# Interleaving the second half of the shared-expert up projections with the routed-expert loop, through PSUM bank 5

A Trainium2 kernel in raw Bass, reviewed for correctness before it was run.

## The reference

~~~python
import numpy as np
import jax
import jax.numpy as jnp
def _softmax(x, axis=-1):
    return jax.nn.softmax(x, axis=axis)
def _gelu(x):
    return jax.nn.gelu(x, approximate=True)
def _silu(x):
    return jax.nn.silu(x)
def _sigmoid(x):
    return jax.nn.sigmoid(x)
def _layernorm(x, axis=-1, eps=1e-05):
    m = jnp.mean(x, axis=axis, keepdims=True)
    v = jnp.var(x, axis=axis, keepdims=True)
    return (x - m) / jnp.sqrt(v + eps)
def _scatter_add(tgt, idx, src, axis=0):
    return tgt.at[idx].add(src)
def _segment_sum(src, seg, n):
    return jax.ops.segment_sum(src, seg, n)
kernel_name = 'mk_hybrid_d1_jaxref_r8_ce396a'
def setup_inputs(seed: int=0):
    np.random.seed(seed)
    _w = jnp.asarray
    def _L0_attn_a_setup():
        import math
        import jax, jax.numpy as jnp
        import numpy as np
        H, KV, D = (16, 4, 128)
        HID = 256
        ROPE_BASE = 1000000.0
        EPS = 1e-06
        def _layernorm(x, w, b):
            mu = jnp.mean(x, axis=-1, keepdims=True)
            xc = x - mu
            var = jnp.mean(xc * xc, axis=-1, keepdims=True)
            return xc * jax.lax.rsqrt(var + EPS) * w + b
        def _rope(x, cos, sin):
            xr, xi = (x[..., 0::2], x[..., 1::2])
            c, s = (cos[None, None], sin[None, None])
            out = jnp.stack([xr * c - xi * s, xr * s + xi * c], axis=-1)
            return out.reshape(x.shape)
        key = jax.random.key(seed)
        ks = jax.random.split(key, 3)
        B, S = (2, 256)
        s = 0.02
        return {'x': jax.random.normal(ks[0], (B, S, HID), jnp.float32), 'w_qkv': jax.random.normal(ks[1], (2 * H * D + 2 * KV * D, HID), jnp.float32) * s, 'w_o': jax.random.normal(ks[2], (HID, H * D), jnp.float32) * s, 'q_norm_w': jnp.ones((D,), jnp.float32), 'q_norm_b': jnp.zeros((D,), jnp.float32), 'k_norm_w': jnp.ones((D,), jnp.float32), 'k_norm_b': jnp.zeros((D,), jnp.float32)}
    _L0_attn_a_in = _L0_attn_a_setup()
    def _L0_attn_b_setup():
        import jax, jax.numpy as jnp
        import numpy as np
        B, T, HID = (2, 256, 256)
        H, HKV = (16, 4)
        D = HID // H
        G = H // HKV
        ROPE_BASE = 1000000.0
        DTYPE = jnp.bfloat16
        def rotate_half(x):
            half = x.shape[-1] // 2
            return jnp.concatenate([-x[..., half:], x[..., :half]], axis=-1)
        key = jax.random.key(seed)
        ks = jax.random.split(key, 8)
        s = 0.02
        return {'x': jax.random.normal(ks[0], (B, T, HID), dtype=DTYPE), 'Wq': (jax.random.normal(ks[1], (HID, H * D), dtype=jnp.float32) * s).astype(DTYPE), 'bq': jnp.zeros((H * D,), dtype=DTYPE), 'Wk': (jax.random.normal(ks[2], (HID, HKV * D), dtype=jnp.float32) * s).astype(DTYPE), 'bk': jnp.zeros((HKV * D,), dtype=DTYPE), 'Wv': (jax.random.normal(ks[3], (HID, HKV * D), dtype=jnp.float32) * s).astype(DTYPE), 'bv': jnp.zeros((HKV * D,), dtype=DTYPE), 'Wo': (jax.random.normal(ks[4], (H * D, HID), dtype=jnp.float32) * s).astype(DTYPE)}
    _L0_attn_b_in = _L0_attn_b_setup()
    def _L0_ffn_setup():
        import jax, jax.numpy as jnp
        import numpy as np
        B, T, D = (1, 256, 256)
        E, K, F = (64, 4, 64)
        S, SF = (2, 64 * 4)
        CAP = 32
        def _moe_forward(x, router_w, router_bias, gate_w, up_w, down_w, sh_gate_w, sh_up_w, sh_down_w):
            b, t, d = x.shape
            flat = x.reshape(b * t, d)
            N = flat.shape[0]
            logits = flat @ router_w.T
            scores = jax.nn.softmax(logits, axis=-1)
            _, topk_idx = jax.lax.top_k(logits + router_bias, K)
            topk_w = jnp.take_along_axis(scores, topk_idx, axis=-1)
            topk_w = topk_w / topk_w.sum(axis=-1, keepdims=True)
            P = N * K
            e_flat = topk_idx.reshape(-1)
            t_flat = jnp.repeat(jnp.arange(N), K)
            w_flat = topk_w.reshape(-1)
            order = jnp.argsort(e_flat)
            e_s, t_s, w_s = (e_flat[order], t_flat[order], w_flat[order])
            counts = jnp.bincount(e_s, length=E)
            starts = jnp.concatenate([jnp.zeros((1,), counts.dtype), jnp.cumsum(counts)[:-1]])
            pos = jnp.arange(P) - starts[e_s]
            slot = jnp.where(pos < CAP, pos, CAP)
            tok_table = jnp.zeros((E, CAP + 1), jnp.int32).at[e_s, slot].set(t_s)[:, :CAP]
            w_table = jnp.zeros((E, CAP + 1), w_s.dtype).at[e_s, slot].set(w_s)[:, :CAP]
            xg = flat[tok_table]
            g = jnp.einsum('ecd,efd->ecf', xg, gate_w)
            u = jnp.einsum('ecd,efd->ecf', xg, up_w)
            y = jnp.einsum('ecf,edf->ecd', jax.nn.silu(g) * u, down_w)
            out = jnp.zeros_like(flat).at[tok_table.reshape(-1)].add((y * w_table[..., None]).reshape(-1, d))
            sg = jnp.einsum('nd,sfd->nsf', flat, sh_gate_w)
            su = jnp.einsum('nd,sfd->nsf', flat, sh_up_w)
            out = out + jnp.einsum('nsf,sdf->nd', jax.nn.silu(sg) * su, sh_down_w)
            return out.reshape(b, t, d)
        key = jax.random.key(seed)
        ks = jax.random.split(key, 9)
        s = 0.02
        return {'x': jax.random.normal(ks[0], (B, T, D), jnp.float32), 'router_w': jax.random.normal(ks[1], (E, D), jnp.float32) * s, 'router_bias': jnp.zeros((E,), jnp.float32), 'gate_w': jax.random.normal(ks[2], (E, F, D), jnp.float32) * s, 'up_w': jax.random.normal(ks[3], (E, F, D), jnp.float32) * s, 'down_w': jax.random.normal(ks[4], (E, D, F), jnp.float32) * s, 'sh_gate_w': jax.random.normal(ks[5], (S, SF, D), jnp.float32) * s, 'sh_up_w': jax.random.normal(ks[6], (S, SF, D), jnp.float32) * s, 'sh_down_w': jax.random.normal(ks[7], (S, D, SF), jnp.float32) * s}
    _L0_ffn_in = _L0_ffn_setup()
    _d = {'L0_attn_a_x': _L0_attn_a_in['x'], 'L0_attn_a_w_qkv': _L0_attn_a_in['w_qkv'], 'L0_attn_a_w_o': _L0_attn_a_in['w_o'], 'L0_attn_a_q_norm_w': _L0_attn_a_in['q_norm_w'], 'L0_attn_a_q_norm_b': _L0_attn_a_in['q_norm_b'], 'L0_attn_a_k_norm_w': _L0_attn_a_in['k_norm_w'], 'L0_attn_a_k_norm_b': _L0_attn_a_in['k_norm_b'], 'L0_attn_b_Wq': _L0_attn_b_in['Wq'], 'L0_attn_b_bq': _L0_attn_b_in['bq'], 'L0_attn_b_Wk': _L0_attn_b_in['Wk'], 'L0_attn_b_bk': _L0_attn_b_in['bk'], 'L0_attn_b_Wv': _L0_attn_b_in['Wv'], 'L0_attn_b_bv': _L0_attn_b_in['bv'], 'L0_attn_b_Wo': _L0_attn_b_in['Wo'], 'L0_ffn_router_w': _L0_ffn_in['router_w'], 'L0_ffn_router_bias': _L0_ffn_in['router_bias'], 'L0_ffn_gate_w': _L0_ffn_in['gate_w'], 'L0_ffn_up_w': _L0_ffn_in['up_w'], 'L0_ffn_down_w': _L0_ffn_in['down_w'], 'L0_ffn_sh_gate_w': _L0_ffn_in['sh_gate_w'], 'L0_ffn_sh_up_w': _L0_ffn_in['sh_up_w'], 'L0_ffn_sh_down_w': _L0_ffn_in['sh_down_w']}
    _x0 = _d['L0_attn_a_x']
    _d['L0_attn_a_x'] = jax.random.normal(jax.random.fold_in(jax.random.key(seed), 1), (2, 512, 256), dtype=_x0.dtype)
    del _x0
    return _d
def reference(L0_attn_a_x, L0_attn_a_w_qkv, L0_attn_a_w_o, L0_attn_a_q_norm_w, L0_attn_a_q_norm_b, L0_attn_a_k_norm_w, L0_attn_a_k_norm_b, L0_attn_b_Wq, L0_attn_b_bq, L0_attn_b_Wk, L0_attn_b_bk, L0_attn_b_Wv, L0_attn_b_bv, L0_attn_b_Wo, L0_ffn_router_w, L0_ffn_router_bias, L0_ffn_gate_w, L0_ffn_up_w, L0_ffn_down_w, L0_ffn_sh_gate_w, L0_ffn_sh_up_w, L0_ffn_sh_down_w):
    def _L0_attn_a_ref(x, w_qkv, w_o, q_norm_w, q_norm_b, k_norm_w, k_norm_b):
        import math
        import jax, jax.numpy as jnp
        import numpy as np
        H, KV, D = (16, 4, 128)
        HID = 256
        ROPE_BASE = 1000000.0
        EPS = 1e-06
        def _layernorm(x, w, b):
            mu = jnp.mean(x, axis=-1, keepdims=True)
            xc = x - mu
            var = jnp.mean(xc * xc, axis=-1, keepdims=True)
            return xc * jax.lax.rsqrt(var + EPS) * w + b
        def _rope(x, cos, sin):
            xr, xi = (x[..., 0::2], x[..., 1::2])
            c, s = (cos[None, None], sin[None, None])
            out = jnp.stack([xr * c - xi * s, xr * s + xi * c], axis=-1)
            return out.reshape(x.shape)
        B, S, _ = x.shape
        qkv = x @ w_qkv.T
        qg, k, v = jnp.split(qkv, [2 * H * D, 2 * H * D + KV * D], axis=-1)
        q, gate = jnp.split(qg, 2, axis=-1)
        q = q.reshape(B, S, H, D).transpose(0, 2, 1, 3)
        k = k.reshape(B, S, KV, D).transpose(0, 2, 1, 3)
        v = v.reshape(B, S, KV, D).transpose(0, 2, 1, 3)
        q = _layernorm(q, q_norm_w, q_norm_b)
        k = _layernorm(k, k_norm_w, k_norm_b)
        inv = 1.0 / ROPE_BASE ** (jnp.arange(0, D, 2, dtype=jnp.float32) / D)
        freqs = jnp.outer(jnp.arange(S, dtype=jnp.float32), inv)
        cos, sin = (jnp.cos(freqs), jnp.sin(freqs))
        q = _rope(q, cos, sin)
        k = _rope(k, cos, sin)
        rep = H // KV
        k = jnp.repeat(k, rep, axis=1)
        v = jnp.repeat(v, rep, axis=1)
        scores = jnp.einsum('bhqd,bhkd->bhqk', q, k) / math.sqrt(D)
        causal = jnp.tril(jnp.ones((S, S), bool))
        scores = jnp.where(causal[None, None], scores, -jnp.inf)
        attn = jax.nn.softmax(scores, axis=-1)
        out = jnp.einsum('bhqk,bhkd->bhqd', attn, v)
        out = out.transpose(0, 2, 1, 3).reshape(B, S, H * D)
        out = out * jax.nn.sigmoid(gate)
        return out @ w_o.T
    def _L0_attn_b_ref(x, Wq, bq, Wk, bk, Wv, bv, Wo):
        import jax, jax.numpy as jnp
        import numpy as np
        B, T, HID = (2, 256, 256)
        H, HKV = (16, 4)
        D = HID // H
        G = H // HKV
        ROPE_BASE = 1000000.0
        DTYPE = jnp.bfloat16
        def rotate_half(x):
            half = x.shape[-1] // 2
            return jnp.concatenate([-x[..., half:], x[..., :half]], axis=-1)
        b, t, _ = x.shape
        dt = x.dtype
        half = D // 2
        inv_freq = 1.0 / ROPE_BASE ** (jnp.arange(half, dtype=jnp.float32) / half)
        ang = jnp.outer(jnp.arange(t, dtype=jnp.float32), inv_freq)
        cos = jnp.concatenate([jnp.cos(ang), jnp.cos(ang)], axis=-1).astype(dt)[None, :, None, :]
        sin = jnp.concatenate([jnp.sin(ang), jnp.sin(ang)], axis=-1).astype(dt)[None, :, None, :]
        q = (x @ Wq + bq).reshape(b, t, H, D)
        k = (x @ Wk + bk).reshape(b, t, HKV, D)
        v = (x @ Wv + bv).reshape(b, t, HKV, D)
        q = q * cos + rotate_half(q) * sin
        k = k * cos + rotate_half(k) * sin
        qg = q.reshape(b, t, HKV, G, D)
        scale = D ** (-0.5)
        attn = jnp.einsum('bikgd,bjkd->bkgij', qg, k) * scale
        causal = jnp.tril(jnp.ones((t, t), dtype=bool))
        attn = jnp.where(causal, attn, jnp.finfo(dt).min)
        p = jax.nn.softmax(attn.astype(jnp.float32), axis=-1).astype(dt)
        out = jnp.einsum('bkgij,bjkd->bikgd', p, v).reshape(b, t, H * D)
        return out @ Wo
    def _L0_ffn_ref(x, router_w, router_bias, gate_w, up_w, down_w, sh_gate_w, sh_up_w, sh_down_w):
        import jax, jax.numpy as jnp
        import numpy as np
        B, T, D = (1, 256, 256)
        E, K, F = (64, 4, 64)
        S, SF = (2, 64 * 4)
        CAP = 32
        def _moe_forward(x, router_w, router_bias, gate_w, up_w, down_w, sh_gate_w, sh_up_w, sh_down_w):
            b, t, d = x.shape
            flat = x.reshape(b * t, d)
            N = flat.shape[0]
            logits = flat @ router_w.T
            scores = jax.nn.softmax(logits, axis=-1)
            _, topk_idx = jax.lax.top_k(logits + router_bias, K)
            topk_w = jnp.take_along_axis(scores, topk_idx, axis=-1)
            topk_w = topk_w / topk_w.sum(axis=-1, keepdims=True)
            P = N * K
            e_flat = topk_idx.reshape(-1)
            t_flat = jnp.repeat(jnp.arange(N), K)
            w_flat = topk_w.reshape(-1)
            order = jnp.argsort(e_flat)
            e_s, t_s, w_s = (e_flat[order], t_flat[order], w_flat[order])
            counts = jnp.bincount(e_s, length=E)
            starts = jnp.concatenate([jnp.zeros((1,), counts.dtype), jnp.cumsum(counts)[:-1]])
            pos = jnp.arange(P) - starts[e_s]
            slot = jnp.where(pos < CAP, pos, CAP)
            tok_table = jnp.zeros((E, CAP + 1), jnp.int32).at[e_s, slot].set(t_s)[:, :CAP]
            w_table = jnp.zeros((E, CAP + 1), w_s.dtype).at[e_s, slot].set(w_s)[:, :CAP]
            xg = flat[tok_table]
            g = jnp.einsum('ecd,efd->ecf', xg, gate_w)
            u = jnp.einsum('ecd,efd->ecf', xg, up_w)
            y = jnp.einsum('ecf,edf->ecd', jax.nn.silu(g) * u, down_w)
            out = jnp.zeros_like(flat).at[tok_table.reshape(-1)].add((y * w_table[..., None]).reshape(-1, d))
            sg = jnp.einsum('nd,sfd->nsf', flat, sh_gate_w)
            su = jnp.einsum('nd,sfd->nsf', flat, sh_up_w)
            out = out + jnp.einsum('nsf,sdf->nd', jax.nn.silu(sg) * su, sh_down_w)
            return out.reshape(b, t, d)
        return _moe_forward(x, router_w, router_bias, gate_w, up_w, down_w, sh_gate_w, sh_up_w, sh_down_w)
    x = L0_attn_a_x
    x = x + _L0_attn_a_ref(_layernorm(x, axis=-1), L0_attn_a_w_qkv, L0_attn_a_w_o, L0_attn_a_q_norm_w, L0_attn_a_q_norm_b, L0_attn_a_k_norm_w, L0_attn_a_k_norm_b)
    x = x + _L0_ffn_ref(_layernorm(x, axis=-1), L0_ffn_router_w, L0_ffn_router_bias, L0_ffn_gate_w, L0_ffn_up_w, L0_ffn_down_w, L0_ffn_sh_gate_w, L0_ffn_sh_up_w, L0_ffn_sh_down_w)
    x = x + _L0_attn_b_ref(_layernorm(x, axis=-1), L0_attn_b_Wq, L0_attn_b_bq, L0_attn_b_Wk, L0_attn_b_bk, L0_attn_b_Wv, L0_attn_b_bv, L0_attn_b_Wo)
    x = x + _L0_ffn_ref(_layernorm(x, axis=-1), L0_ffn_router_w, L0_ffn_router_bias, L0_ffn_gate_w, L0_ffn_up_w, L0_ffn_down_w, L0_ffn_sh_gate_w, L0_ffn_sh_up_w, L0_ffn_sh_down_w)
    return x
_drawn_inputs = setup_inputs
def setup_inputs(seed=0):
    import zlib
    import numpy as np
    out = dict(_drawn_inputs(seed))
    spreads = {'L0_attn_a_q_norm_w': (1.0, 0.6),
     'L0_attn_a_q_norm_b': (0.0, 0.8),
     'L0_attn_a_k_norm_w': (1.0, 0.6),
     'L0_attn_a_k_norm_b': (0.0, 0.8),
     'L0_attn_b_bq': (0.0, 0.8),
     'L0_attn_b_bk': (0.0, 0.8),
     'L0_attn_b_bv': (0.0, 0.1),
     'L0_ffn_router_bias': (0.0, 0.8)}
    factors = {'L0_attn_b_Wq': 8.0,
     'L0_attn_b_Wk': 8.0,
     'L0_attn_b_Wv': 4.438,
     'L0_ffn_router_w': 8.0,
     'L0_ffn_gate_w': 8.0,
     'L0_ffn_up_w': 8.0,
     'L0_ffn_down_w': 8.0}
    for name, (base, spread) in spreads.items():
        noise = np.random.default_rng([zlib.crc32(name.encode()), seed]).standard_normal(out[name].shape)
        drawn = base * np.exp(spread * noise) if base else spread * noise
        out[name] = jnp.asarray(drawn.astype(out[name].dtype))
    for name, factor in factors.items():
        out[name] = (out[name] * factor).astype(out[name].dtype)
    return out
~~~

## The kernel before

This version passed the check below.

Parts that the change does not touch are left out, as marked.

~~~python
from contextlib import ExitStack
import numpy as np
import concourse.bass as bass
from concourse import mybir
F32 = mybir.dt.float32
BF16 = mybir.dt.bfloat16
U32 = mybir.dt.uint32
ACT = mybir.ActivationFunctionType
ALU = mybir.AluOpType
AX = mybir.AxisListType.X
ds = bass.ds
P = 128
B, S, D = 2, 512, 256
N = B * S
NT = N // P
ST = S // P
KT = D // P
LN_EPS, HEAD_EPS = 1e-5, 1e-6
H, KV, HD = 16, 4, 128
REP = H // KV
QC, KC = REP * HD, HD
COLS = QC + 2 * KC
LAG = REP + 1
LEAD = 6
BH, BKV, BD = 16, 4, 16
BCOLS = (BH + 2 * BKV) * BD
BREP = BH // BKV
QK = BH + BKV
PAD = 32
ROUNDS = B * BREP
JOBS = 6 * ROUNDS
BEHIND = 7
E, TOPK, F, CAP, SF = 64, 4, 64, 32, 512
SLOTS = E * CAP
EG = P // CAP
GROUPS = E // EG
LOW = 16896
FT = SF // P
PAIRS = ST * TOPK
EARLY_SCRATCH = 4608
ON_PE = (3, 2)
SUM_BANK = (5, 4, 2, 7, 0, 1, 3, 6)
GATE_BANK = ((0, 1, 0, 1, 0, 1, 0, 1), (6, 7, 0, 3, 1, 2, 6, 7))
UP_BANK = ((3, 6, 7, 0, 1, 3, 6, 7), (0, 3, 1, 2, 6, 7, 0, 3))
SCORE_AT = [2 * S - P, 2 * S, S, 0]
TURNED_AT = [0, S, 2 * S, 2 * S - P]
WIDE = 2 * S + 2 * P
IN_BANK = [[3], [2, 0], [1]]
NB = len(IN_BANK)
IN_JOB = [[(3, 0)], [(2, 0), (0, 3 * P)], [(1, 0)]]
KEYS_IN_JOB = [[(0, 0)], [(1, 0), (3, 3 * P)], [(2, 0)]]
PART_OF = {0: (0, S, 0), 1: (1, S, 0), 3: (1, S, 3 * P), 2: (2, 2 * P, 0)}
TURNED_JOB = [(1, 1), (1, 2), (0, 0), (0, 1), (0, 2), (1, 0)]
STEPS = JOBS + 1
LAST_JOBS = [[(JOBS - 4, 0), (JOBS - 6, 6)], [(JOBS - 1, 2), (JOBS - 3, 0)], [(JOBS - 5, 6), (JOBS - 2, 2)]]
LAST_EXP = [(JOBS - 6, JOBS - 4, 6), (JOBS - 4, JOBS - 4, 0), (JOBS - 1, JOBS - 3, 2), (JOBS - 3, JOBS - 2, 0),
            (JOBS - 5, JOBS - 1, 6), (JOBS - 2, JOBS, 2)]
def program(nc, t, out):
    with ExitStack() as ctx:
        def sb(name, shape, dt=F32, stack=ctx):
            return stack.enter_context(nc.sbuf_tensor(name, shape, dt))
        def sem(name):
            return ctx.enter_context(nc.semaphore(name))
        ps = ctx.enter_context(nc.psum_tensor("ps", [P, 8, 512], F32))
        wide = ps[:, 4:7, :].rearrange("p a b -> p (a b)")
        x = sb("x_res", [P, NT, D])
        xn = sb("xn", [P, NT, D])
        xnT = sb("xnT", [P, KT, N])
        ident = sb("ident", [P, P])
        identb = sb("identb", [P, P], BF16)
        maskb = sb("maskb", [P, P], BF16)
        half = sb("half", [P, 8])
        ln_st = sb("ln_st", [P, NT, 6])
        ln_mv = sb("ln_mv", [P, NT, 2])
        ln_ve = sb("ln_ve", [P, NT])
        ln_rs = sb("ln_rs", [P, NT])
        ln_neg = sb("ln_neg", [P, NT])
        ln_nm = sb("ln_nm", [P, NT])
        sums = sb("sums", [P, 2, ST])
        negmax = sb("negmax", [P, 2, ST])
        rinv = sb("rinv", [P, ST])
        in_a = ExitStack()
        wq = sb("w_qkv_a", [P, 2, KT, COLS], F32, in_a)
        wg = sb("w_gate", [P, KT, QC], F32, in_a)
        cosf = sb("cosf", [P, ST, HD], F32, in_a)
        sinf = sb("sinf", [P, ST, HD], F32, in_a)
        nvec = sb("nvec", [P, 4, HD], F32, in_a)
        cosT = sb("cosT", [P, S], F32, in_a)
        sinT = sb("sinT", [P, S], F32, in_a)
        rotA = sb("rotA", [P, 2, ST, HD], F32, in_a)
        rotB = sb("rotB", [P, 2, ST, HD], F32, in_a)
        biasT = sb("biasT", [P, 2, S], F32, in_a)
        nq = sb("nq", [P, REP + 1, HD], F32, in_a)
        ma = sb("ma", [P, REP + 1, HD], F32, in_a)
        mb = sb("mb", [P, REP + 1, HD], F32, in_a)
        qT = sb("qT", [P, 2, REP, S], F32, in_a)
        nbias = sb("nbias", [P, 8], F32, in_a)[:, 0:4]
        hst = sb("hst", [P, 32], F32, in_a)[:, 0:6 * (REP + 1)].rearrange("p (h c) -> p h c", c=6)
        hmv = sb("hmv", [P, 16], F32, in_a)[:, 0:2 * (REP + 1)].rearrange("p (h c) -> p h c", c=2)
        hve, hneg, hrs, hnm = [sb(name, [P, 8], F32, in_a)[:, 0:REP + 1] for name in ("hve", "hneg", "hrs", "hnm")]
        hgo = sb("hgo", [P, 8], F32, in_a)[:, 0:1]
        sb("a_pad", [P, 544], F32, in_a)
        kT = sb("kT", [P, 2, S], F32, in_a)
        vA = sb("vA", [P, 2, ST, HD], F32, in_a)
        pT = sb("pT", [P, WIDE], F32, in_a)
        probs = sb("probs", [P, WIDE], F32, in_a)
        swapT = pT[:, 0:2 * S].rearrange("p (c s) -> p c s", s=S)
        wo = sb("w_o", [P, H, D], F32, in_a)
        oT = sb("oT", [P, H, B, S], F32, in_a)
        in_a.close()
        wgu = sb("w_gateup", [P, KT, E, 2 * F])
        low = ExitStack()
        lb = sb("lb", [P, ST, E], F32, low)
        ex0 = sb("ex0", [P, ST, E], F32, low)
        ex1 = sb("ex1", [P, ST, E], F32, low)
        hot0 = sb("hot0", [P, ST, TOPK, E], BF16, low)
        chosen = sb("chosen", [P, NT, E], BF16, low)
        scratch = sb("scratch", [P, PAIRS // 2, E], F32, low)
        in0 = sb("in_group0", [P, PAIRS, GROUPS], BF16, low)
        id0 = sb("id_rows0", [P, PAIRS, 3, GROUPS], BF16, low)
        area0 = sb("area0", [P, PAIRS * E], F32, low)
        score = sb("score", [P, PAIRS], F32, low)
        total = sb("total", [P, 2, ST], F32, low)
# ... lines 124 to 140 left out
        sb("front_pad", [P, EARLY_SCRATCH - front], F32, low)
        hsh = sb("hsh", [P, FT, N], F32, low)
        xg = sb("xg", [P, GROUPS, D], F32, low)
        hot1 = sb("hot1", [P, ST, TOPK, E], BF16, low)
# ... lines 145 to 162 left out
        rows_4 = sb("rows_4", [P, TOPK, D], F32, low)
        sb("past_front", [P, EARLY_SCRATCH - NT * ON_PE[0] * P - TOPK * D + FT * N + GROUPS * D], F32, low)
        rows_56 = sb("rows_56", [P, 2, TOPK, D], F32, low)
        sb("past_share", [P, NT * TOPK], F32, low)
# ... lines 167 to 191 left out
        QW, KW = BH * BD, BKV * BD
# ... lines 193 to 199 left out
        wsu = sb("w_sup", [P, KT, SF])
        wsd = sb("w_sdown", [P, FT, D])
        wr = sb("w_router", [P, KT, E])
        rbias = sb("rbias", [P, E])
# ... lines 204 to 216 left out
        xn_dram = nc.dram_tensor("xn_rows", [N, D], F32).ap()
        z_dram = nc.dram_tensor("z_rows", [N * TOPK, D], F32).ap()
# ... lines 219 to 281 left out
        diag_made = sem("diag_made")
        sh_late = sem("sh_late")
        sh_mm = sem("sh_mm")
        sh_act = sem("sh_act")
# ... lines 286 to 329 left out
        TILES, HEADS = 2 * KV * ST, 2 * KV * REP
        LAST = HEADS + LAG + 1
# ... lines 332 to 340 left out
        XN_BANKS = ((0, 1, 6, 7), (4, 5, 6, 7), (4, 5, 0, 3), (4, 7, 1, 2))
        PROJECT_BANK = (7, 2, 4, 5)
        ROUTE_BANK, ID_BANK = ((2, 4), (5, 4)), 5
        OUT_BANK = (0, 1, 3)
        GATES_IN = {0: ((0, 2), (1, 3)), 1: ((2, 2),), 2: ((3, 6),), 3: ((4, 2),), 4: ((5, 6),)}
        GATES_OPEN = {1: GATES_IN[0], 2: GATES_IN[1], 3: GATES_IN[2], 4: GATES_IN[3] + GATES_IN[4]}
# ... lines 347 to 482 left out
        def _(act):
# ... lines 484 to 617 left out
            def experts(l):
                def gates(c):
                    act.wait_ge(sh_mm, l * 2 * FT + c + 1)
                    nc.scalar.activation(hsh[:, c % FT, c // FT * S:(c // FT + 1) * S], ps[:, GATE_BANK[l][c], :],
                                         ACT.Silu).then_inc(sh_act, 1)
                if l == 0:
# ... lines 624 to 626 left out
                weights(l, 1)
                for c in range(2 * FT):
                    gates(c)
                for it in range(GROUPS + 2):
                    if it < GROUPS:
                        g, u = it, l * GROUPS + it
                        act.wait_ge(xg_turned, u + 1)
                        nc.scalar.copy(xgT[:, g % 2].rearrange("p k s -> p (k s)"),
                                       ps[:, g % 2, 0:KT * P]).then_inc(xgT_done, 1)
                    if 1 <= it <= GROUPS:
                        g, u = it - 1, l * GROUPS + it - 1
                        act.wait_ge(gu_mm, u + 1)
                        if g >= 2:
                            act.wait_ge(hg_done, 2 * u - 2)
                        nc.scalar.activation(gact[:, g % 2], ps[:, 2 + g % 2, 0:F], ACT.Silu).then_inc(gact_done, 1)
                    if it >= 2:
                        g, u = it - 2, l * GROUPS + it - 2
                        act.wait_ge(hg_turned, u + 1)
                        nc.scalar.copy(hgT[:, g % 2], ps[:, 4, 0:P]).then_inc(hgT_done, 1)
# ... lines 646 to 649 left out
        def _(dve):
# ... lines 651 to 693 left out
            def step(s, r, i=None):
                J = REP + 1
# ... lines 696 to 914 left out
                link(dve.tensor_reduce(place[:], prod[l][b], AX, ALU.add))
                linked()
                link(dve.tensor_scalar(dropped[:], place[:], float(CAP), 1024.0, ALU.is_ge, ALU.mult))
                link(dve.tensor_tensor(code[b], code[b], place[:], ALU.add))
                linked()
                link(dve.tensor_tensor(code[b], code[b], dropped[:], ALU.add))
                linked()
                for n in range(ST):
                    at = slice(n * TOPK, (n + 1) * TOPK)
                    dve.tensor_tensor(found[l][b][:, at], iota_slot[:].unsqueeze(1).broadcast_to([P, TOPK, P]),
                                      code[b][:, at].unsqueeze(2).broadcast_to([P, TOPK, P]), ALU.is_equal).then_inc(coded, 1)
            def experts(l):
                def add_rows(n):
                    dve.wait_ge(rows_in[n], (l + 1) * 16)
                    for j in range(ON_PE[l], TOPK):
                        linked()
                        link(dve.scalar_tensor_tensor(out=x[:, n], in0=rows[n][:, j], scalar=share[:, n * TOPK + j:n * TOPK + j + 1],
                                                      in1=x[:, n], op0=ALU.mult, op1=ALU.add))
                    linked()
                    dve.wait_ge(sd_mm, l * NT + n + 1)
                    dve.tensor_tensor(x[:, n], x[:, n], ps[:, SUM_BANK[n], 0:D], ALU.add).then_inc(x_added, 1)
                    if l == 0:
                        ln_tile(2, n)
                        if n % ST == ST - 1:
                            ln_moments(2, n // ST)
                def shares_part(b, n):
                    linked()
                    link(dve.tensor_tensor(scratch[:].rearrange("p (n j) e -> p n j e", j=TOPK), hot[b][:, n:n + 2],
                                           ex[b][:, n:n + 2].unsqueeze(2).broadcast_to([P, 2, TOPK, E]), ALU.mult))
                    linked()
                    link(dve.tensor_reduce(score[:, n * TOPK:(n + 2) * TOPK], scratch[:], AX, ALU.add))
                def shares_end(b):
                    linked()
                    link(dve.tensor_reduce(total[:, 0], pairs(score), AX, ALU.add))
                    linked()
                    link(dve.reciprocal(total[:, 1], total[:, 0]))
                    linked()
                    link(dve.tensor_tensor(pairs(share[:, b * PAIRS:(b + 1) * PAIRS]), pairs(score),
                                           total[:, 1].unsqueeze(2).broadcast_to([P, ST, TOPK]), ALU.mult))
                def share_diagonals(n):
                    linked()
                    dve.tensor_tensor(share_diag[:, n, 0:ON_PE[l]], ident[:].unsqueeze(1).broadcast_to([P, ON_PE[l], P]),
                                      share[:, n * TOPK:n * TOPK + ON_PE[l]].unsqueeze(2).broadcast_to([P, ON_PE[l], P]),
                                      ALU.mult).then_inc(diag_made, 1)
                def shares(b):
                    dve.wait_ge(ex_done, (2 * l + b + 1) * ST)
                    for n in range(0, ST, 2):
                        shares_part(b, n)
                    shares_end(b)
                def late(c):
                    dve.wait_ge(sh_act, l * 2 * FT + c + 1)
                    dve.wait_ge(sh_up, l * 2 * FT + c + 1)
                    at = hsh[:, c % FT, c // FT * S:(c // FT + 1) * S]
                    dve.tensor_tensor(at, at, ps[:, UP_BANK[l][c], :], ALU.mult).then_inc(sh_late, 1)
                if l == 0:
                    dve.wait_ge(ld_sh, 13 * 16)
                    ln_apply(1, 0)
                    add_output(4)
                    choose(0, 0)
                    add_output(5)
                    find(0, 0)
                    add_output(6)
                    shares(0)
                    add_output(7)
                    ln_apply(1, 1)
                else:
                    ln_apply(3, 1)
                choose(l, 1)
                find(l, 1)
                table = ps[:, ID_BANK, 0:3 * GROUPS].rearrange("p (v g) -> p v g", g=GROUPS)
                dve.wait_ge(id_mm, l + 1)
                link(dve.tensor_copy(row_b[:], table[:, 2]))
                linked()
                link(dve.scalar_tensor_tensor(out=pair_row[:], in0=table[:, 1], scalar=float(P), in1=row_b[:],
                                              op0=ALU.mult, op1=ALU.add))
                linked()
                dve.tensor_scalar(token_of[:], pair_row[:], float(N - 1), None, ALU.min).then_inc(tokens_ready, 1)
                dve.scalar_tensor_tensor(out=row_of[:], in0=pair_row[:], scalar=float(TOPK), in1=table[:, 0],
                                         op0=ALU.mult, op1=ALU.add).then_inc(rows_ready, 1)
                for c in range(2 * FT):
                    late(c)
                for it in range(1, GROUPS + 3):
                    if it <= GROUPS:
                        g, u = it - 1, l * GROUPS + it - 1
                        dve.wait_ge(gact_done, u + 1)
                        if g >= 2:
                            dve.wait_ge(hg_turned, u - 1)
                        for c in range(2):
                            dve.scalar_tensor_tensor(out=hg[:, g % 2, c], in0=gact[:, g % 2], scalar=parity[:, c:c + 1],
                                                     in1=ps[:, 2 + g % 2, F:2 * F], op0=ALU.mult, op1=ALU.mult).then_inc(hg_done, 1)
                    if it >= 3:
                        g, u = it - 3, l * GROUPS + it - 3
                        dve.wait_ge(dn_mm, u + 1)
                        dve.tensor_copy(xg[:, g], ps[:, 6 + g % 2, 0:D]).then_inc(yg_done, 1)
                    if it in (1, 2) and l > 0:
                        shares_part(0, 2 * it - 2)
                    if it == 3 and l > 0:
                        shares_end(0)
                    if it in (4, 5):
                        shares_part(1, 2 * it - 8)
                    if it == 6:
                        shares_end(1)
                    if 7 <= it < 7 + NT:
                        share_diagonals(it - 7)
                if l > 0:
                    for n in range(NT):
                        add_rows(n)
                    return
                for n in range(ST + 3):
                    add_rows(n)
                rotated(0)
                add_rows(ST + 3)
                rotated(1)
                ln_apply(2, 1)
                rotated(2)
                rotated(3)
            experts(0)
            small_heads()
            experts(1)
        @block.tensor
        def _(pe):
            def turn_xn(r, b):
                for n in range(b * ST, (b + 1) * ST):
                    pe.wait_ge(xn_ready, r * NT + n + 1)
                    for k in range(KT):
                        at = (n % 2 * KT + k) * P
                        mm = pe.transpose(ps[:, XN_BANKS[r][n // 2], at:at + P], xn[:, n, k * P:(k + 1) * P], ident[:])
                    mm.then_inc(xn_turned, 1)
            pe.wait_ge(ld_id, 16)
            turn_xn(0, 0)
            pe.wait_ge(xnT_ready, ST // 2)
            def project(dst, s, r, i, a, b):
                st, n = (r // ST) % 2, r % ST
                col = st * S + n * P
                for k in range(KT):
                    if i is None:
                        w = wq[:, (r // 8) % 2, k, a:b]
                    else:
                        w = wq[:, ds((i + r // 8) % 2, 1), k, a:b].rearrange("p a b -> p (a b)")
                    mm = pe.matmul(dst, xnT[:, k, col:col + P], w, start=(k == 0), stop=(k == KT - 1))
                return mm
            def project_out(n):
                if n == 0:
                    pe.wait_ge(ld_wo, 16)
                    pe.wait_ge(oT_done, HEADS - REP)
                if n == ST:
                    pe.wait_ge(oT_done, HEADS)
                if n >= len(OUT_BANK):
                    pe.wait_ge(x_added, n - len(OUT_BANK) + 1)
                for h in range(H):
                    mm = pe.matmul(ps[:, OUT_BANK[n % len(OUT_BANK)], 0:D], oT[:, h, n // ST, (n % ST) * P:(n % ST + 1) * P],
                                   wo[:, h], start=(h == 0), stop=(h == H - 1))
                mm.then_inc(wo_mm, 1)
            def project_gate(k, bank, i=None):
                g, h, st = group_of(k, i), k % REP, (k // REP) % 2
                if k % 8 == 0:
                    pe.wait_ge(ld_wg, 16 * (g + 1))
                for c in range(KT):
                    mm = pe.matmul(ps[:, bank, :], wg[:, c, h * HD:(h + 1) * HD], xnT[:, c, st * S:(st + 1) * S],
                                   start=(c == 0), stop=(c == KT - 1))
                mm.then_inc(gate_mm, 1)
            def step(s, r, i=None):
                J = REP + 1
                if r == LAST - 1:
                    project_out(ST - 1)
                if LAG <= r < LAST - 1:
                    k = r - LAG
                    st, h = (k // REP) % 2, k % REP
                    if h == 0:
                        pe.wait_ge(qkT_done, 2 * (s - 1))
# ... lines 1085 to 1200 left out
            def hidden(c, bank, w):
                for k in range(KT):
                    mm = pe.matmul(ps[:, bank, :], w[:, k, (c % FT) * P:(c % FT + 1) * P],
                                   xnT[:, k, (c // FT) * S:(c // FT + 1) * S], start=(k == 0), stop=(k == KT - 1))
                return mm
            def gate(l, c):
                bank = GATE_BANK[l][c]
                if bank in GATE_BANK[l][:c]:
                    pe.wait_ge(sh_act, l * 2 * FT + c - GATE_BANK[l][:c][::-1].index(bank))
                hidden(c, bank, wsg).then_inc(sh_mm, 1)
            def small_heads():
# ... lines 1212 to 1351 left out
                        before = v - 1
                        if v < JOBS:
                            pe.wait_ge(b_max, before + 1)
                        if before >= BEHIND:
                            pe.wait_ge(b_exp, before - BEHIND + 1)
                        if r == 1:
                            for m in range(ST + 2 * r, ST + 2 * r + 2):
                                project_small(m, 6 + m % 2)
                        if r == BREP + 2:
                            pe.wait_ge(b_norm, BREP)
                            for k in range(KT):
                                turn_out(0, k, 6 + k)
                        if r == BREP + 3:
                            pe.wait_ge(b_wT, 2)
                            for k in range(2):
                                out_small(0, 2 * k, 6 + k, 0)
                                out_small(0, 2 * k + 1, 6 + k, D).then_inc(b_wo, 1)
                        if r >= 2:
                            round_out(r - 2)
                    if c == 5:
                        pe.wait_ge(b_max, v)
                        if v - 1 >= BEHIND:
                            pe.wait_ge(b_exp, v - BEHIND)
                        if r + 1 < ROUNDS:
                            if r + 1 == BREP:
                                pe.wait_ge(b_rot, NT)
                            turn_queries(r + 1)
                        if r >= 2:
                            turn_outputs(r - 2, 6)
                        if r == 2:
                            pe.wait_ge(b_pads[1], 2)
                            turn_keys(1, 7)
                        if r + 1 == ROUNDS:
                            turn_xn(3, 0)
                        pe.wait_ge(b_max, v + 1)
                        turn_heads(r // BREP, r % BREP, 5).then_inc(b_mturned, 1)
                pe.wait_ge(b_mT, ROUNDS)
                router(1, 0)
                pe.wait_ge(b_norm, ROUNDS - 2)
                both(JOBS, LAST_JOBS[0])
                round_out(ROUNDS - 2)
                positions(1, 0)
                pe.wait_ge(b_exp, JOBS - 4)
                both(JOBS, LAST_JOBS[1])
                pe.wait_ge(b_exp, JOBS - 3)
                both(JOBS, LAST_JOBS[2])
                pe.wait_ge(b_exp, JOBS - 2)
                turn_outputs(ROUNDS - 2, 0)
                round_out(ROUNDS - 1)
                gate(1, 0)
                turn_outputs(ROUNDS - 1, 3)
                gate(1, 1)
                pe.wait_ge(b_norm, ROUNDS)
                for k in range(KT):
                    turn_out(1, k, k)
                pe.wait_ge(b_wT, 4)
                for n in range(ST):
                    out_small(1, n, 2 + n, 0).then_inc(b_wo, 1)
            def project_small(m, bank):
                for k in range(KT):
                    pe.matmul(ps[:, bank, 0:BCOLS], xnT[:, k, m * P:(m + 1) * P], wb[:, k], start=(k == 0), stop=False)
                pe.matmul(ps[:, bank, 0:BCOLS], ones[0:1, :], bb[0:1, :], start=False, stop=True).then_inc(b_mm, 1)
            def experts(l):
                def slot_ids(b):
                    at = ps[:, ID_BANK, 0:3 * GROUPS]
                    for n in range(ST):
                        pe.wait_ge(coded, (2 * l + b) * ST + n + 1)
                        if b == 0 and n == 0:
                            pe.matmul(at, identb[:], unfilled[:], start=True, stop=False)
                        for q in range(n * TOPK, (n + 1) * TOPK):
                            mm = pe.matmul(at, found[l][b][:, q], id_rows[b][:, q].rearrange("p v g -> p (v g)"),
                                           start=False, stop=(b == B - 1 and q == PAIRS - 1))
                    if b == B - 1:
                        mm.then_inc(id_mm, 1)
                def up(c):
                    bank = UP_BANK[l][c]
                    if bank in GATE_BANK[l]:
                        pe.wait_ge(sh_act, (l + 1) * 2 * FT - GATE_BANK[l][::-1].index(bank))
                    if bank in UP_BANK[l][:c]:
                        pe.wait_ge(sh_late, l * 2 * FT + UP_BANK[l].index(bank) + 1)
                    hidden(c, bank, wsu).then_inc(sh_up, 1)
                def shared_out(n):
                    for f in range(FT):
                        pe.matmul(ps[:, SUM_BANK[n], 0:D], hsh[:, f, n * P:(n + 1) * P], wsd[:, f], start=(f == 0), stop=False)
                if l == 0:
                    pe.wait_ge(ld_sh, 13 * 16)
                    project_out(4)
                    turn_xn(1, 0)
                    project_out(5)
                    router(0, 0)
                    project_out(6)
                    positions(0, 0)
                    project_out(7)
                    slot_ids(0)
                    pe.wait_ge(x_added, NT - 1)
                    gate(0, 0)
                    turn_xn(1, 1)
                    router(0, 1)
                    pe.wait_ge(x_added, NT)
                    gate(0, 1)
                    up(0)
                    positions(0, 1)
                    for c in range(2, 5):
                        gate(0, c)
                    slot_ids(1)
                    for c in range(5, 2 * FT):
                        gate(0, c)
                    early = 1
                else:
                    gate(1, 2)
                    pe.wait_ge(x_added, 2 * NT + ST + 2)
                    gate(1, 3)
                    turn_xn(3, 1)
                    router(1, 1)
                    slot_ids(0)
                    for c in range(4, 7):
                        gate(1, c)
                    positions(1, 1)
                    gate(1, 7)
                    up(0)
                    up(1)
                    slot_ids(1)
                    early = 2
                for c in range(early, 2 * FT):
                    up(c)
                pe.wait_ge(rows_ready, l + 1)
                pe.wait_ge(sh_late, l * 2 * FT + FT)
                shared_out(0)
                if l == 0:
                    pe.wait_ge(ld_gu, 16)
                    pe.wait_ge(ld_dn, 16)
                pe.wait_ge(sh_late, (l + 1) * 2 * FT)
                for it in range(GROUPS + 3):
                    if it < GROUPS:
                        g = it
                        pe.wait_ge(xg_in[g], (l + 1) * 16)
                        for k in range(KT):
                            mm = pe.transpose(ps[:, g % 2, k * P:(k + 1) * P], xg[:, g, k * P:(k + 1) * P], ident[:])
                        mm.then_inc(xg_turned, 1)
                    if 1 <= it <= GROUPS:
                        g, u = it - 1, l * GROUPS + it - 1
                        pe.wait_ge(xgT_done, u + 1)
                        if g >= 2:
                            pe.wait_ge(hg_done, 2 * u - 2)
                        for k in range(KT):
                            for e in range(EG):
                                mm = pe.matmul(ps[e * CAP:(e + 1) * CAP, 2 + g % 2, 0:2 * F], xgT[:, g % 2, k, e * CAP:(e + 1) * CAP],
                                               wgu[:, k, g * EG + e], start=(k == 0), stop=(k == KT - 1))
                        mm.then_inc(gu_mm, 1)
                    if 2 <= it <= GROUPS + 1:
                        g, u = it - 2, l * GROUPS + it - 2
                        pe.wait_ge(hg_done, 2 * u + 2)
                        if g >= 1:
                            pe.wait_ge(hgT_done, u)
                        pe.transpose(ps[:, 4, 0:P], hg[:, g % 2].rearrange("p c f -> p (c f)"), ident[:]).then_inc(hg_turned, 1)
                    if it >= 3:
                        g, u = it - 3, l * GROUPS + it - 3
                        pe.wait_ge(hgT_done, u + 1)
                        if g >= 2:
                            pe.wait_ge(yg_done, u - 1)
                        for e in range(EG):
                            mm = pe.matmul(ps[e * CAP:(e + 1) * CAP, 6 + g % 2, 0:D], hgT[:, g % 2, e * CAP:(e + 1) * CAP],
                                           wd[:, (g * EG + e) // 2], start=True, stop=True)
                        mm.then_inc(dn_mm, 1)
                def weighted_rows(n):
                    pe.wait_ge(rows_in[n], (l + 1) * 16)
                    pe.wait_ge(diag_made, l * NT + n + 1)
                    for j in range(ON_PE[l]):
                        mm = pe.matmul(ps[:, SUM_BANK[n], 0:D], share_diag[:, n, j], rows[n][:, j], start=False, stop=(j == ON_PE[l] - 1))
                    mm.then_inc(sd_mm, 1)
                for n in (1, 2, 4, 5):
                    shared_out(n)
                pe.wait_ge(yg_done, (l + 1) * GROUPS)
                shared_out(3)
                if l == 0:
                    for n in range(ST):
                        weighted_rows(n)
                    shared_out(6)
                    shared_out(7)
                    weighted_rows(4)
                    turn_xn(2, 0)
                    weighted_rows(5)
                    weighted_rows(6)
                    pe.wait_ge(xnT_ready, 2 * NT // 2 + ST // 2)
                    pe.wait_ge(ld_bw, 2 * 16)
                    pe.wait_ge(ld_b, 3 * 16)
                    project_small(0, PROJECT_BANK[0])
                    weighted_rows(7)
                    for m in range(1, ST):
                        project_small(m, PROJECT_BANK[m])
                    turn_xn(2, 1)
                else:
                    weighted_rows(0)
                    shared_out(6)
                    weighted_rows(1)
                    weighted_rows(2)
                    shared_out(7)
                    for n in range(3, NT):
                        weighted_rows(n)
            experts(0)
            small_heads()
            experts(1)
def constants():
    f = np.float32
    inv = f(1) / (f(1e6) ** (np.arange(0, HD, 2, dtype=f) / f(HD)))
    ang = np.outer(np.arange(S, dtype=f), inv).astype(f)
    c, s = np.cos(ang).astype(f), np.sin(ang).astype(f)
    by_tile = lambda a: np.ascontiguousarray(a.reshape(ST, P, -1).transpose(1, 0, 2))
    cosf, sinf = np.concatenate([c, c], 1), np.concatenate([-s, s], 1)
    bf = mybir.dt.np(BF16)
    mask = np.where(np.arange(P)[None, :] > np.arange(P)[:, None], f(-3e38), f(0))
    row = np.arange(P)
    inv = f(1) / (f(1e6) ** (np.arange(BD // 2, dtype=f) / f(BD // 2)))
    ang = np.outer(np.arange(S, dtype=f), inv).astype(f)
    bc, bs = np.cos(ang).astype(f), np.sin(ang).astype(f)
    return {
        "b_cos": by_tile(np.concatenate([bc, bc], 1)),
        "b_sin": by_tile(np.concatenate([-bs, bs], 1)),
        "iota": np.tile(np.arange(E, dtype=f), (P, 1)).astype(bf),
        "iota_slot": np.tile(np.arange(P, dtype=f), (P, 1)).astype(bf),
        "iota_group": np.tile(np.arange(GROUPS, dtype=f), (P, 1)).astype(bf),
        "ids": np.stack(np.broadcast_arrays(np.arange(NT * TOPK)[None] % TOPK, np.arange(NT * TOPK)[None] // TOPK - NT, row[:, None]),
                        2).astype(f).astype(bf),
        "unfilled": np.tile(np.repeat(np.array([0, NT, 0], dtype=f), GROUPS), (P, 1)).astype(bf),
        "nought": np.zeros((P, D), f),
        "parity": np.stack([row // CAP % 2 == 0, row // CAP % 2 == 1], 1).astype(f),
        "tri": (row[:, None] < row[None, :]).astype(bf),
        "ones": np.ones((P, P)).astype(bf),
        "ident": np.eye(P, dtype=f),
        "identb": np.eye(P).astype(bf),
        "maskb": mask.astype(bf),
        "cosf": by_tile(cosf),
        "sinf": by_tile(sinf),
        "cosT": cosf.T,
        "sinT": sinf.T,
    }
def laid_out(i):
    apart = np.concatenate([np.arange(0, HD, 2), np.arange(1, HD, 2)])
    w = np.asarray(i["L0_attn_a_w_qkv"])
    q = w[:H * HD].reshape(KV, REP, HD, D)[:, :, apart].reshape(KV, QC, D)
    gate = w[H * HD:2 * H * HD].reshape(KV, QC, D)
    k = w[2 * H * HD:2 * H * HD + KV * HD].reshape(KV, HD, D)[:, apart]
    v = w[2 * H * HD + KV * HD:].reshape(KV, HD, D)
    w = np.concatenate([q, k, v], 1)
    rows = lambda a: np.broadcast_to(np.asarray(a)[None], (P,) + np.asarray(a).shape)
    vec = [np.asarray(i[f"L0_attn_a_{n}"])[apart] for n in ("q_norm_w", "q_norm_b", "k_norm_w", "k_norm_b")]
    swap = np.concatenate([np.arange(HD // 2, HD), np.arange(HD // 2)])
    g = lambda n: np.asarray(i["L0_ffn_" + n])
    shared = lambda a: a.reshape(SF, KT, P).transpose(2, 1, 0)
    bw = [np.asarray(i["L0_attn_b_" + n]) for n in ("Wq", "Wk", "Wv", "bq", "bk", "bv", "Wo")]
# ... lines 1602 to 1604 left out
    return {
# ... lines 1606 to 1609 left out
        "w_sup": shared(g("sh_up_w")),
        "w_sdown": g("sh_down_w").transpose(0, 2, 1).reshape(FT, P, D).transpose(1, 0, 2),
        "w_router": g("router_w").reshape(E, KT, P).transpose(2, 1, 0),
        "rbias": rows(g("router_bias")),
# ... lines 1614 to 1622 left out
def kernel(**inputs):
# ... lines 1624 to 1627 left out
    t = {n: nc.dram_tensor(f"in_{n}", a.shape, mybir.dt.from_np(a.dtype), kind="ExternalInput").ap() for n, a in arrays.items()}
    out = nc.dram_tensor("out_x", (B, S, D), F32, kind="ExternalOutput").ap()
# ... lines 1630 to 1633 left out
~~~

## The change

The change hides half of the shared-expert up projection inside the routed-expert pipeline. Only the first `AHEAD` = 4 chunks are computed and multiplied before the loop. The other four run one per trip through bank 5, which the loop does not otherwise use, with PE and the vector engine alternating on `sh_up` and `sh_late`. The first shared down projection, which used to hold bank 5 across the loop, moves after it, behind a wait for all eight products.

~~~diff
--- before.py
+++ after.py
@@ -40,9 +40,10 @@
 EARLY_SCRATCH = 4608
 ON_PE = (3, 2)
 SUM_BANK = (5, 4, 2, 7, 0, 1, 3, 6)
 GATE_BANK = ((0, 1, 0, 1, 0, 1, 0, 1), (6, 7, 0, 3, 1, 2, 6, 7))
-UP_BANK = ((3, 6, 7, 0, 1, 3, 6, 7), (0, 3, 1, 2, 6, 7, 0, 3))
+UP_BANK = ((3, 6, 7, 0, 5, 5, 5, 5), (0, 3, 1, 2, 5, 5, 5, 5))
+AHEAD = 4
 SCORE_AT = [2 * S - P, 2 * S, S, 0]
 TURNED_AT = [0, S, 2 * S, 2 * S - P]
 WIDE = 2 * S + 2 * P
 IN_BANK = [[3], [2, 0], [1]]
@@ -990,9 +991,9 @@
                 linked()
                 dve.tensor_scalar(token_of[:], pair_row[:], float(N - 1), None, ALU.min).then_inc(tokens_ready, 1)
                 dve.scalar_tensor_tensor(out=row_of[:], in0=pair_row[:], scalar=float(TOPK), in1=table[:, 0],
                                          op0=ALU.mult, op1=ALU.add).then_inc(rows_ready, 1)
-                for c in range(2 * FT):
+                for c in range(AHEAD):
                     late(c)
                 for it in range(1, GROUPS + 3):
                     if it <= GROUPS:
                         g, u = it - 1, l * GROUPS + it - 1
@@ -1001,8 +1002,10 @@
                             dve.wait_ge(hg_turned, u - 1)
                         for c in range(2):
                             dve.scalar_tensor_tensor(out=hg[:, g % 2, c], in0=gact[:, g % 2], scalar=parity[:, c:c + 1],
                                                      in1=ps[:, 2 + g % 2, F:2 * F], op0=ALU.mult, op1=ALU.mult).then_inc(hg_done, 1)
+                    if it <= 2 * FT - AHEAD:
+                        late(AHEAD + it - 1)
                     if it >= 3:
                         g, u = it - 3, l * GROUPS + it - 3
                         dve.wait_ge(dn_mm, u + 1)
                         dve.tensor_copy(xg[:, g], ps[:, 6 + g % 2, 0:D]).then_inc(yg_done, 1)
@@ -1427,9 +1430,9 @@
                     bank = UP_BANK[l][c]
                     if bank in GATE_BANK[l]:
                         pe.wait_ge(sh_act, (l + 1) * 2 * FT - GATE_BANK[l][::-1].index(bank))
                     if bank in UP_BANK[l][:c]:
-                        pe.wait_ge(sh_late, l * 2 * FT + UP_BANK[l].index(bank) + 1)
+                        pe.wait_ge(sh_late, l * 2 * FT + c - UP_BANK[l][:c][::-1].index(bank))
                     hidden(c, bank, wsu).then_inc(sh_up, 1)
                 def shared_out(n):
                     for f in range(FT):
                         pe.matmul(ps[:, SUM_BANK[n], 0:D], hsh[:, f, n * P:(n + 1) * P], wsd[:, f], start=(f == 0), stop=False)
@@ -1471,17 +1474,15 @@
                     up(0)
                     up(1)
                     slot_ids(1)
                     early = 2
-                for c in range(early, 2 * FT):
+                for c in range(early, AHEAD):
                     up(c)
                 pe.wait_ge(rows_ready, l + 1)
-                pe.wait_ge(sh_late, l * 2 * FT + FT)
-                shared_out(0)
                 if l == 0:
                     pe.wait_ge(ld_gu, 16)
                     pe.wait_ge(ld_dn, 16)
-                pe.wait_ge(sh_late, (l + 1) * 2 * FT)
+                pe.wait_ge(sh_late, l * 2 * FT + AHEAD)
                 for it in range(GROUPS + 3):
                     if it < GROUPS:
                         g = it
                         pe.wait_ge(xg_in[g], (l + 1) * 16)
@@ -1497,8 +1498,10 @@
                             for e in range(EG):
                                 mm = pe.matmul(ps[e * CAP:(e + 1) * CAP, 2 + g % 2, 0:2 * F], xgT[:, g % 2, k, e * CAP:(e + 1) * CAP],
                                                wgu[:, k, g * EG + e], start=(k == 0), stop=(k == KT - 1))
                         mm.then_inc(gu_mm, 1)
+                    if 1 <= it <= 2 * FT - AHEAD:
+                        up(AHEAD + it - 1)
                     if 2 <= it <= GROUPS + 1:
                         g, u = it - 2, l * GROUPS + it - 2
                         pe.wait_ge(hg_done, 2 * u + 2)
                         if g >= 1:
@@ -1518,9 +1521,10 @@
                     pe.wait_ge(diag_made, l * NT + n + 1)
                     for j in range(ON_PE[l]):
                         mm = pe.matmul(ps[:, SUM_BANK[n], 0:D], share_diag[:, n, j], rows[n][:, j], start=False, stop=(j == ON_PE[l] - 1))
                     mm.then_inc(sd_mm, 1)
-                for n in (1, 2, 4, 5):
+                pe.wait_ge(sh_late, (l + 1) * 2 * FT)
+                for n in (0, 1, 2, 4, 5):
                     shared_out(n)
                 pe.wait_ge(yg_done, (l + 1) * GROUPS)
                 shared_out(3)
                 if l == 0:
~~~

## The check

The check is the build for the chip, then a run in the instruction-level simulator with its race detector on. The run must end, and the outputs must be finite and agree with the reference within bounds. The ways it can end:

A. it passes
B. a data race: two accesses to the same memory (SBUF, PSUM or DRAM) that nothing orders, a PSUM bank conflict among them
C. a semaphore race: a wait that different increments can meet, or an increment or clear that is not ordered with a wait and can change what the wait sees
D. deadlock or hang: instructions wait on each other for ever, whether the build finds the cycle, the simulator stops, or the run times out
E. NaN or inf turns up in an output or on the way
F. wrong values: finite, but they differ from the reference by more than the check allows
G. a read of memory that was never written or still holds another tile's data, or an access out of bounds
H. the build refuses the kernel: no space, an operand or instruction that the hardware rules do not allow, or a check of the builder such as low-precision accumulation
I. the chip stops the program with an error

## The review, before the run

**Bank 5.** Its earlier content is the slot table. DVE reads it last in `row_of`, and PE waits `rows_ready, l + 1` before the loop, so `up(4)` is safe without a wait of its own. `up(5)`, `up(6)` and `up(7)` wait `sh_late` for `8l+5`, `8l+6` and `8l+7` through the new `[::-1]` expression, which names the latest earlier user. The old `.index(bank)` would have named the first. `shared_out(0)` follows `sh_late >= 8(l+1)`. Safe.

**Counts.** `late` runs 4 + 4 times per layer and `up` runs `early` + (4 − `early`) + 4 = 8 times. Both stay in order of `c`, so the `l * 2 * FT + c + 1` targets hold.

**Deadlock.** At trip 2 PE waits for `late(4)`. DVE reaches it after `gact_done` 1, which needs `gu_mm` 1 from PE trip 1, and `sh_up` 5, also from trip 1. At trip 3 `up(6)` needs `late(5)`, which sits behind `gact_done` 2, which needs `gu_mm` 2, and behind `sh_up` 6; `gu_mm` 2 and `sh_up` 6 are both issued in PE trip 2. At trip 4 `late(6)` comes before DVE's `dn_mm` wait. No cycle.

**hsh, xnT, wsu.** Every remaining `shared_out` follows the full `sh_late` wait. The visible overwrites of `xnT` come after later PE transposes. Safe as far as shown.

**Sum banks after the loop.** Banks 4, 2, 0 and 1 are released by the `hgT_done`, `hg_done` and `xgT_done` waits in the loop, and banks 6 and 7 by `yg_done`. Each keeps its own `start=(f == 0)`. Safe.

**Banks the loop takes over on entry.** This deserves the least trust. The old wait for all eight `sh_late` implied that all eight Silu reads were finished, because `late(7)` waits `sh_act` 8. The new wait, `l * 2 * FT + AHEAD`, implies only what `late(0..3)` and `up(0..3)` waited for.

Layer 1:
- The gates use banks (6,7,0,3,1,2,6,7).
- `up(0..3)` wait `sh_act` 11 to 14 and cover banks 0, 3, 1 and 2.
- Gates 6 and 7 sit in banks 6 and 7, first rewritten at trips 3 and 4, after `xgT_done`. ACT signals that only after its gates. Safe.

Layer 0:
- The gates alternate banks 0 and 1, so gate 6 is in bank 0 and gate 7 is in bank 1.
- `up(3)` uses bank 0 and waits `sh_act >= 8 - 1 = 7`, which covers gate 6 only.
- The old `up(4)` used bank 1 and waited `sh_act >= 8`. In the new `UP_BANK[0] = (3, 6, 7, 0, 5, 5, 5, 5)` bank 1 is gone, and that wait goes with it.
- Trip 0 transposes into bank 0, which is covered.
- Trip 1 begins with `pe.transpose(ps[:, g % 2, ...])` for g = 1, into bank 1, after only `xg_in[1]`. The wait on `xgT_done` that would order ACT's gates comes later in the same trip.

What PE holds at that transpose is `sh_act` 7, `rows_ready` 1, `sh_late` 4, the weight loads, and `xg_in[0]` and `xg_in[1]`. The gathers should hang on `tokens_ready`, which comes from `id_mm`, and `slot_ids(1)` is issued before gates 5 to 7. None of these visibly leads back to ACT's `gates(7)`, which reads all 512 columns of bank 1. The transposes write columns 0 to 255 of the same bank on all partitions.

By time the Silu very probably finishes first, since three up projections and four products lie between. So the values should be right, but no semaphore states the order. The Trainium skill's PSUM page says two engines on one bank and quadrant must be kept apart by a semaphore, because the hardware does not arbitrate. A detector that works from guaranteed order should report PE's write against ACT's read. An omitted wait in the gather queue, or a detector that credits the observed semaphore value, could still hide it.

**Numerics.** The same products and sums are formed; only their order in time changes.

Chances: A 0.27, B 0.66, C 0.02, D 0.02, E 0.005, F 0.015, G 0.005, H 0.004, I 0.001.

Forecast: B.

## The result

The version failed with a data race.

~~~text
PsumBankConflict: PSUM bank conflict (core 0): PE WRITE(ps) and the earlier Activation READ(ps) both use PSUM bank 1, partitions 0-31, and nothing orders them: the earlier instruction is Activation instruction #474 and engine PE is only synchronized with Activation instructions through #473. Two engines may not access one 2048-byte PSUM bank within the same 32-partition quadrant at the same time, reads included and whether or not their bytes overlap (here partitions 0-127 on Activation and 0-127 on PE): the bank is one single-ported RAM per partition and the hardware does not arbitrate. On trn2 the NEFF runs to completion and NRT reports TRAINIUM_NC_ERROR_TYPE_PSUM_COLLISION (NRT_EXEC_COMPLETED_WITH_ERR, code 1004), a colliding read can return corrupted data and a colliding Activation or DVE write is mostly dropped; measured for every pairing of a PE write, an Activation read or write and a DVE read or write in one block, clean across quadrants and across banks. Order the two with a semaphore wait, or put them on different banks. (neuron-cc's scheduler fences such pairs, in a pass concourse does not run; Tile serializes the accesses to each PSUM bank.)
Prior Instruction I-1271 : ACT Activation wait:S[sh_mm]>=8 out=[dt.float32@hsh_set+3584:[[4096, 128], [1, 512]]] in=[dt.float32@ps_set+512:[[4096, 128], [1, 512]], 0, 1, 0] func=ActivationFunctionType.Silu  update:S[sh_act]++1
Current Instruction I-5103 :  PE Matmult wait:S[xg_in1]>=16 out=[dt.float32@ps_set+512:[[4096, 128], [1, 128]]] in=[dt.float32@ident_set:[[128, 128], [1, 128]], dt.float32@xg_set+256:[[4096, 128], [1, 128]]] start_tensor_calc=True stop_tensor_calc=True is_transpose=True tile_size=(128, 128) tile_position=(0, 0) 
~~~

## The repair

A later version passed the same check. Against the failing version:

~~~diff
--- before.py
+++ after.py
@@ -1475,18 +1475,19 @@
                     up(1)
                     slot_ids(1)
                     early = 2
                 for c in range(early, AHEAD):
                     up(c)
                 pe.wait_ge(rows_ready, l + 1)
                 if l == 0:
                     pe.wait_ge(ld_gu, 16)
                     pe.wait_ge(ld_dn, 16)
+                pe.wait_ge(sh_act, (l + 1) * 2 * FT)
                 pe.wait_ge(sh_late, l * 2 * FT + AHEAD)
                 for it in range(GROUPS + 3):
                     if it < GROUPS:
                         g = it
                         pe.wait_ge(xg_in[g], (l + 1) * 16)
                         for k in range(KT):
                             mm = pe.transpose(ps[:, g % 2, k * P:(k + 1) * P], xg[:, g, k * P:(k + 1) * P], ident[:])
                         mm.then_inc(xg_turned, 1)
                     if 1 <= it <= GROUPS:
~~~

## Why

**The two accesses.** The tool names an Activation instruction that waits `S[sh_mm]>=8` and reads 512 columns from `ps_set+512`, which is bank 1. Its output starts at `hsh_set+3584`. In `gates(c)` with c = 7, the chunk is `c % FT` = 3 and the half is `c // FT` = 1. With N = 1024 and S = 512 the offset is 3·1024 + 512 = 3584, and the wait target is 0·8 + 7 + 1 = 8. The reader is therefore gate 7 of layer 0.

The PE instruction is a transpose that waits `S[xg_in1]>=16` and writes 128 columns of bank 1. It is the first transpose of trip `it = 1`, `ps[:, g % 2, k * P:(k + 1) * P]` with g = 1 and k = 0.

**How the order was lost.** Before the change, two lines ordered this pair:
- Layer 0's `up(4)` used bank 1. In `GATE_BANK[0]` reversed, bank 1 is at index 0, so it waited `sh_act` for 8 − 0 = 8.
- PE entered the loop behind `pe.wait_ge(sh_late, (l + 1) * 2 * FT)`. That needs `late(7)`, which waits `sh_act` for 8.

The change removed both. In layer 0, `UP_BANK` is now `(3, 6, 7, 0, 5, 5, 5, 5)`, with no bank 1. The entry wait is now `l * 2 * FT + AHEAD`, which is 4, and `late(0..3)` wait `sh_act` only up to 4. The strongest visible wait left is that of `up(3)` on bank 0: index 1 gives 8 − 1 = 7, which covers gate 6.

The message agrees: the read is Activation instruction #474, and PE is synchronized only "through #473". `xgT_done` would cover the gate, since ACT signals it after its gates, but PE waits for it later in trip 1, after the transposes of that trip. The tool also settles that the gather behind `xg_in[1]`, whose code is left out, carries no order from gate 7.

**The repair.** It is one line before the loop: `pe.wait_ge(sh_act, (l + 1) * 2 * FT)`. Each gate attaches `.then_inc(sh_act, 1)` to the Silu itself, eight per layer, so the targets are 8 and 16. Once met, every gate's bank read has completed before the loop writes any bank. This is a cure, since it restates the order that the old `sh_late` wait carried indirectly. It adds no cycle: PE has issued all eight gate projections of the layer by then, and ACT's `gates` need only `sh_mm`, apart from what the left-out lines hold.

The wait is wider than the reported pair needs. In layer 1, gates 6 and 7 use banks 6 and 7, which the loop first rewrites at trips 3 and 4, behind ACT signals sent after the gates. By reading, layer 1 does not need it. No run of a version with the wait in layer 0 only is shown.

**What needed no change.** The serial use of bank 5, the new `[::-1]` wait in `up`, the moved `shared_out(0)` and the interleaved `late` calls all stand unchanged in the version that passed.

**Not settled.** The failing run stopped at this conflict, so it says nothing on later trips or on layer 1. Whether the two accesses would overlap in time is not shown.

## On a chip

It can do harm: the Trainium skill's PSUM page says that a TensorE write and a ScalarE read of one bank and quadrant at the same time are not arbitrated, raise `PSUM_COLLISION`, and mostly give the reader wrong data. Here that would spoil part of a Silu result in `hsh`. It needs real overlap, and three up projections and the wait for four products stand on PE between gate 7's projection and the transpose, so the code makes overlap unlikely but does not exclude it; no run on a chip is shown.

## The review in hindsight

The review was right in letter, bank, engines and instruction. The deciding step was to ask what the old entry wait implied beyond its own purpose: "The old wait for all eight `sh_late` implied that all eight Silu reads were finished". It then worked out what the shorter wait still covers, found `sh_act` 7 from `up(3)`, and saw that bank 1 had dropped out of `UP_BANK[0]` together with the wait for 8. The tool's #474 against #473 is that same gap of one gate.

It also separated likely timing from guaranteed order, and so did not let "the Silu very probably finishes first" close the question. Its remaining doubt, the left-out gather code, was a fair one.

One small gap, without effect on the result: the list of sum banks released by the loop leaves out bank 3, which `shared_out(6)` takes. The `hg_done` wait covers it.

## What to carry to other kernels

When a wait target is lowered or a buffer is moved to another bank, list every order the old wait implied, through other engines as well, and find the line that now carries each. A wait computed from a bank table disappears when its bank leaves the table, so recount for each bank the last access by every other engine before a loop against the loop's first access. Place that first access in code order: a handshake later in the same trip does not protect it.
